# A change to a kernel

A Trainium2 kernel in raw Bass. Each change is traced through the code before it is run; then its result is given, and at the end why.

## The inputs

From the reference program:

~~~python
kernel_name = 'mk_gps_d1_gnn_r8_09e7db'
~~~

The reference program's inputs, by name, type and shape:

~~~text
x: float32 [6250, 512]
src: int32 [100000]
dst: int32 [100000]
L0_gnn_W_src: float32 [512, 512]
L0_gnn_b_src: float32 [512]
L0_gnn_W_dst: float32 [512, 512]
L0_gnn_b_dst: float32 [512]
L0_gnn_W_val: float32 [512, 512]
L0_gnn_b_val: float32 [512]
L0_gnn_attn_l: float32 [8, 64]
L0_gnn_attn_r: float32 [8, 64]
L0_mix_Wq: float32 [512, 512]
L0_mix_Wk: float32 [512, 512]
L0_mix_Wv: float32 [512, 512]
L0_mix_Wo: float32 [512, 512]
L0_mix_omega_q: float32 [64, 64]
L0_mix_omega_k: float32 [64, 64]
L0_ffn_gate_w: float32 [1, 512, 8]
L0_ffn_experts: float32 [8, 512, 512]
~~~

## The kernel

This version passes the check below. Parts that the changes do not touch are left out, as marked.

~~~python
import concourse.bass as bass
from concourse import mybir
from contextlib import ExitStack
FP32 = mybir.dt.float32
INT32 = mybir.dt.int32
BF16 = mybir.dt.bfloat16
ALU = mybir.AluOpType
ACT = mybir.ActivationFunctionType
AX = mybir.AxisListType
N, D = 6250, 512
E = 100000
H, F = 8, 64
P = 125
T = N // P
ET = E // P
KC = D // 128
GT = 2 * P
G = N // GT
C = H // 2
NCH = 16
CL = E // NCH
CT = CL // P
X = 8
CAP = N // X
SLOT = 112
XT = 7
XR = SLOT * XT
ROWS = X * XR
RING = 16
# ... lines 30 to 35 stand in the diff
MIDS = ET // TOPS
TB = 4
NB = -(-CT // TB)
# ... lines 39 to 45 left out
class Steps:
    def __init__(self, eng, sem, passed=None):
        self.passed = passed
        self.eng, self.sem, self.base, self.n, self.i, self.per = eng, sem, 0, 0, 0, 0
    def loop(self, i, per):
        if self.per == 0:
            self.base += self.n
        self.n, self.i, self.per = 0, i, per
    def end(self, trips):
        assert self.n == self.per, (self.n, self.per)
        self.base, self.n, self.i, self.per = self.base + trips * self.per, 0, 0, 0
    def done(self, ins, apart=False):
        self.n += 1
        ins.then_inc(self.sem, 1)
        self.eng.wait_ge(self.sem, self.i * self.per + self.base + self.n)
        if apart:
            self.eng.sem_inc(self.passed, 1)
def trips(eng, n, trip):
    trip(0)
    with eng.Fori(1, n) as i:
        trip(i)
def staggered(eng, stages, steps=None, per=0):
# ... lines 68 to 86 left out
def gps_layer(nc, x, srcT, dstT, dst, W_src, b_src, W_dst, b_dst, W_val, b_val, attn_l, attn_r,
              Wq, Wk, Wv, Wo, omega_q, omega_k, gate_w, experts, out):
    ctx = ExitStack()
    with ctx:
        def sb(name, shape, dt=FP32):
            return ctx.enter_context(nc.sbuf_tensor(name, shape, dt))
        def sem(name):
            return ctx.enter_context(nc.semaphore(name))
        def dram(name, shape):
            return nc.dram_tensor(name, shape, FP32, kind="Internal").ap()
        el_tab = dram("el_tab", (N, H))
# ... lines 98 to 100 left out
        er_starts = dram("er_starts", (E, H))
# ... lines 102 to 104 left out
        R1 = sb("R1", [128, 26024])
        R2 = sb("R2", [128, 16384])
        xnT_all = R1[:, 0:KC * N].rearrange("p (k n) -> p k n", k=KC)
# ... lines 108 to 113 left out
        EW = R2[0:P, 0:ET * H].rearrange("p (t h) -> p t h", h=H)
        WS = [R2[:, 6400 + 2048 * i:8448 + 2048 * i].rearrange("p (k n) -> p k n", k=KC) for i in range(4)]
        w_vg, w_k, w_v, w_q = WS
        w_o = WS[0]
        ring = R2[0:P, 6400:6400 + RING * D].rearrange("p (s n) -> p s n", s=RING)
        ELP = R2[0:P, 0:ET * H].rearrange("p (g c h) -> p g c h", c=NCH, h=H)
# ... lines 120 to 138 stand in the diff
        before = sb("before", [128, 128])
        omk = sb("omk", [128, 128])
        omq = sb("omq", [128, 128])
        half2 = sb("half2", [128, 2])
        bval = R2[0:P, 15616:16128]
        welr = R2[:, 16128:16192].rearrange("p (k n) -> p k n", k=KC)
        belr = R2[0:P, 16192:16208]
        gw = sb("gw", [128, KC, X])
        eps = sb("eps", [128, 1])
        kvb = R1[:, 25000:25512].rearrange("p (c n) -> p c n", c=C)
        kob = R1[:, 25512:26024].rearrange("p (c n) -> p c n", c=C)
        blank = R1[0:P, 25000:25000 + XW]
        accd = R2[0:P, 14592:14592 + T * H].rearrange("p (t h) -> p t h", t=T)
        kvacc = sb("kvacc", [128, 2, 258])
        hi_tab = sb("hi_tab", [1, T + 1], INT32)
# ... lines 154 to 168 stand in the diff
        ts2 = wk(3000, 1000)
        ts23 = ts2.rearrange("p (k n) -> p k n", k=KC)
        phi = wk(4000, 1024).rearrange("p (j n) -> p j n", j=2)
# ... lines 172 to 204 left out
        noff = sb("noff", [P, T])
        tb = [sb(f"tb{i}", [P, T]) for i in range(3)]
        sm = sb("sm", [P, 8, X])
        smi = sb("smi", [P, 4, X], INT32)
# ... lines 209 to 213 left out
        ps = ctx.enter_context(nc.psum_tensor("ps", [128, 8, 512], FP32))
        def two(b, rows=128):
            return ps[0:rows, b:b + 2, 0:500]
# ... lines 217 to 223 stand in the diff
            zero_written weights_kept tile_free vals_ready slots_ready onehot_free acc_free welr_ready
            xn_transposed v_ones fq_read kt_psum lq_read vg_psum v_copied fk_read fk_psum kt_copied qt_psum
            phi_ready kv_added kv_psum qt_copied fq_psum kvb_ready phiq_ready qkv_psum seg_t_psum negdst_ready
            f_psum cmp_ready hi_psum weights_ready weights_psum hi_ready msg_ready onehot_ready xT6_ready
            gate_read gate_psum xn2_ready xn2_transposed col_ready col_psum cnt_ready cnt_psum pre_ready
# ... lines 229 to 237 stand in the diff
        xm_out = [sem(f"xm_out{j}") for j in range(2)]
        gathered = [sem(f"gathered{q}") for q in range(PAIRS)]
        xs_loaded = [sem(f"xs_loaded{q}") for q in range(NX)]
        out_written = [sem(f"out_written{q}") for q in range(NX)]
        def rows(tab, t):
            return tab[bass.ds(t * P, P), :]
        block = ctx.enter_context(nc.Block())
        @block.sync
# ... lines 246 to 309 stand in the diff
                eng.dma_start(xT[b], xnT_all[:, :, bass.ds(g * GT, GT)]).then_inc(xT_loaded[b], 16)
            def store_val(g, b):
                for j in range(2):
                    eng.wait_ge(S["vg_read"], 2 * g + j + 1)
                    eng.dma_start(rows(val_tab, 2 * g + j), vout[:, j, :]).then_inc(val_written[j], 16)
            load_xT(0, 0, None)
            def zero_xs(t):
                eng.dma_start(rows(xs_tab, t), blank).then_inc(S["zero_written"], 16)
            def trip(i):
                load_xT(2 * i + 1, 1, 4 * i)
                store_val(2 * i, 0)
                zero_xs(4 * i)
                zero_xs(4 * i + 1)
                load_xT(2 * i + 2, 0, 4 * i + 2)
# ... lines 324 to 330 stand in the diff
            eng.dma_start(xs_tab[N:ROWS, :], blank[0:ROWS - N, :]).then_inc(S["zero_written"], 16)
            eng.wait_ge(S["lq_psum"], G)
# ... lines 333 to 339 stand in the diff
                    eng.wait_ge(xm_out[j], 16 * g)
                    eng.dma_start(xm[0:P, j, :], rows(x, 2 * g + j)).then_inc(xm_in[j], 16)
                for j in range(2):
                    eng.wait_ge(S["xm_ready"], 2 * g + j + 1)
                    eng.dma_start(rows(xm_tab, 2 * g + j), xm[0:P, j, :]).then_inc(xm_out[j], 16)
# ... lines 345 to 347 left out
            eng.wait_ge(S["wo_psum"], 2 * G)
# ... lines 349 to 379 left out
            for e_ in range(X):
                eng.dma_start(exp_w[:, e_, :, :], experts[e_].rearrange(wv4, p=128)).then_inc(S["experts_loaded"], 16)
            eng.wait_ge(S["scattered"], 16 * T)
            eng.wait_ge(S["x1_kept"], 16 * T)
            def trip(i):
                for m in range(2 * XT):
                    n, q, r = 2 * XT * i + m, m % NX, 2 * i + m // NX
                    eng.wait_ge(out_written[q], 16 * r)
                    eng.dma_start(xs[q], xs_tab[bass.ds(n * SLOT, SLOT), :]).then_inc(xs_loaded[q], 16)
            trips(eng, X // 2, trip)
            for q in range(NX):
                eng.wait_ge(out_written[q], 16 * X)
# ... lines 392 to 397 stand in the diff
            for t_ in (ident, halves, half2, before):
                st.done(eng.memset(t_[:, :], 0.0))
# ... lines 400 to 404 left out
            st.done(eng.affine_select(out=ident[:, :], in_=ident[:, :], compare_op=ALU.not_equal, fill=1.0, base=0,
                                      pattern=[[-1, 128]], channel_multiplier=1))
            st.done(eng.affine_select(out=before[:, :], in_=before[:, :], compare_op=ALU.is_ge, fill=1.0, base=0,
                                      pattern=[[-1, 128]], channel_multiplier=1))
            for r in range(2):
# ... lines 410 to 423 stand in the diff
                for t in range(T):
                    eng.indirect_dma_start(out=look[:, w_ * t:w_ * t + w_].bitcast(INT32), out_offset=None, in_=tab_,
# ... lines 426 to 451 stand in the diff
            st.done(eng.memset(one125[:, :], float(P)))
            st.done(eng.memset(zrow[:, :], 0.0))
# ... lines 454 to 456 left out
            eng.sem_inc(S["iota_ready"], 1)
            for j in range(2):
                eng.wait_ge(val_written[j], 16 * G)
            def gather_pair(u):
                for s in range(2):
                    eng.indirect_dma_start(out=ring[:, (2 * u + s) % RING, :], out_offset=None, in_=val_tab[:, :],
                                           in_offset=bass.IndirectOffsetOnAxis(ap=src_i[:, 2 * u + s:2 * u + s + 1], axis=0))\
# ... lines 464 to 490 left out
        def _(pe):
            pe.sem_inc(S["tile_free"], RING)
            pe.sem_inc(S["onehot_free"], 2)
            pe.sem_inc(S["acc_free"], 2)
# ... lines 495 to 529 stand in the diff
            pe.wait_ge(S["elr_ready"], G)
            pe.wait_ge(S["v_ones"], 1)
            def group(g, b, u):
                pe.wait_ge(xT_loaded[b], 16 * (u + 1))
                pe.wait_ge(S["fq_read"], g)
                for c in range(C):
                    for k in range(KC):
                        last = mm(chunk(0, c, 0, GT), w_k[:, k, 128 * c:128 * c + 128], xT[b][:, k, :], k == 0, k == KC - 1)
                last.then_inc(S["kt_psum"], 1)
                pe.wait_ge(S["lq_read"], g)
                def values(j):
                    pe.wait_ge(S["vg_read"], 2 * g + j)
                    for k in range(KC):
                        last = mm(ps[0:P, 2, :], xT[b][:, k, j * P:j * P + P], w_vg[:, k, :], k == 0, k == KC - 1)
                    last.then_inc(S["vg_psum"], 1)
                    pe.wait_ge(S["v_copied"], 2 * g + j)
                    for k in range(KC):
                        last = mm(ps[0:P, 3, :], xT[b][:, k, j * P:j * P + P], w_v[:, k, :], k == 0, k == KC - 1)
# ... lines 548 to 579 left out
            def trip(i):
                group(2 * i, 0, i)
                group(2 * i + 1, 1, i)
# ... lines 583 to 669 left out
            def trip(i):
                pe.wait_ge(S["col_ready"], i + 1)
                mm(ps[0:P, 0, 0:X], ones[0:P, 0:P], sm[:, 0, :]).then_inc(S["col_psum"], 1)
# ... lines 673 to 696 left out
            def product(n, s, e_):
                pe.wait_ge(S["xsT_copied"], n + 1)
                pe.wait_ge(S["y_ready"], max(n - 1, 0) if isinstance(n, int) else n - 1)
                for k in range(KC):
                    last = mm(ps[0:SLOT, 6 + s, :], xsT[s][:, k * SLOT:k * SLOT + SLOT],
                              exp_w[:, bass.ds(e_, 1), k, :].rearrange("p a n -> p (a n)"), k == 0, k == KC - 1)
                last.then_inc(S["y_psum"], 1)
            def trip(i, final=False):
                for m in range(2 * XT):
                    if not (final and m == 2 * XT - 1):
                        turn_xs(i * 2 * XT + m + 1, (m + 1) % 2)
                    product(i * 2 * XT + m, m % 2, 2 * i + m // XT)
# ... lines 709 to 712 left out
            trip(X // 2 - 1, True)
        @block.scalar
# ... lines 715 to 746 stand in the diff
                fn(ts, two(0), ACT.Copy, scale=SCALE).then_inc(S["kt_copied"], 1)
                fn(ts2, two(0), ACT.Square, scale=SCALE).then_inc(S["kt_copied"], 1)
                def v_copy(j):
                    act.wait_ge(S["v_psum"], 2 * g + j + 1)
                    act.wait_ge(S["kv_psum"], g)
                    fn(vext[0:P, j, :, 0:128], ps[0:P, 3, :].rearrange("p (c n) -> p c n", c=C), ACT.Copy).then_inc(S["v_copied"], 1)
                v_copy(0)
                for j in range(2):
                    act.wait_ge(S["fk_read"], 4 * g + 2 * j + 2)
                    fn(phi[0:P, j, :], phi[0:P, j, :], ACT.Exp).then_inc(S["kexp_done"], 1)
# ... lines 757 to 766 left out
            def trip(g):
                group(g)
# ... lines 769 to 796 left out
            def block_onehots(c):
                lo = act.value_load(hi_tab[0:1, bass.ds(c, 1)], min_val=0, max_val=ET // 2 - 1)
                hi = act.value_load(hi_tab[0:1, bass.ds(c + 1, 1)], min_val=0, max_val=ET // 2 - 1)
# ... lines 800 to 804 left out
                fn(iota_f[0:P, :], iota_f[0:P, :], ACT.Identity, bias=one125[0:P, :]).then_inc(S["act_step"], 1)
                act.wait_ge(S["act_step"], 2 * (hi + c) + 2 + c + 1)
# ... lines 807 to 809 left out
            def copy_sums(c, hi):
                act.wait_ge(S["onehot_free"], 2 * (hi + c) + 2 + 2)
                a = c % 2
                fn(acc[:, bass.ds(c, 1), 0:D].rearrange("p a n -> p (a n)"), ps[0:P, bass.ds(2 * a, 1), :].rearrange("p a n -> p (a n)"), ACT.Copy)\
                    .then_inc(S["block_summed"], 1)
# ... lines 815 to 821 stand in the diff
            def last_xn2(c):
                if isinstance(c, int) and c >= T - 4:
                    copy_xn2(c)
            staggered(act, ((0, lambda c: copy_sums(c, block_onehots(c))), (2, deviation2), (4, last_xn2)))
            def trip(i):
                for s in range(2):
                    n = 2 * i + s
                    act.wait_ge(S["xs_transposed"], n + 1)
                    act.wait_ge(S["y_psum"], max(n - 1, 0) if isinstance(n, int) else n - 1)
                    fn(xsT[s], ps[:, 4 + s, 0:KC * SLOT], ACT.Copy).then_inc(S["xsT_copied"], 1)
            trips(act, X * XT // 2, trip)
# ... lines 833 to 868 stand in the diff
                st.done(v.tensor_tensor(out=l3, in0=row, in1=node.unsqueeze(2).to_broadcast([P, T, n]), op=ALU.is_lt))
                st.done(v.tensor_reduce(out=out_, in_=l3, axis=AX.X, op=ALU.add))
            def look_at(n):
# ... lines 872 to 878 stand in the diff
                st.done(v.tensor_copy(slot_g[:, :], start))
                v.sem_inc(S["row_ready"], 1)
            def first_tile():
                v.wait_ge(S["looked_up"], 16 * T)
                below(look_at(MIDS), MIDS, tmp)
                st.done(v.scalar_tensor_tensor(out=start, in0=start, scalar=float(MIDS), in1=tmp, op0=ALU.mult, op1=ALU.add))
                st.done(v.tensor_scalar(start, start, -1.0, 0.0, ALU.add, ALU.max))
                st.done(v.tensor_copy(slot_g[:, :], start))
                v.sem_inc(S["row_ready"], 1)
            def first_edge():
                v.wait_ge(S["looked_up"], 32 * T)
                below(look_at(P), P, tmp)
# ... lines 891 to 900 stand in the diff
                st.done(v.scalar_tensor_tensor(out=start, in0=tmp, scalar=float(1 - NCH * CL), in1=start, op0=ALU.mult, op1=ALU.add))
# ... lines 902 to 928 stand in the diff
            def trip(g):
                st.loop(g, 3)
                def values(j):
                    v.wait_ge(S["vg_psum"], 2 * g + j + 1)
                    v.wait_ge(val_written[j], 16 * g)
                    v.tensor_tensor(out=vout[:, j, :], in0=ps[0:P, 2, :], in1=bval[:, :], op=ALU.add).then_inc(S["vg_read"], 1)
# ... lines 935 to 975 left out
            def add_x(g):
                for j in range(2):
                    v.wait_ge(S["wo_psum"], 2 * g + j + 1)
                    v.wait_ge(xm_in[j], 16 * (g + 1))
                    v.tensor_tensor(out=xm[0:P, j, :], in0=xm[0:P, j, :], in1=ps[0:P, 4 + j, :], op=ALU.add).then_inc(S["xm_ready"], 1)
# ... lines 981 to 987 left out
            add_x(G - 1)
            st.done(v.tensor_reduce(out=same[:, 0:X], in_=ident[:, :].rearrange("q (a b) -> q b a", b=X), axis=AX.X, op=ALU.add))
# ... lines 990 to 995 stand in the diff
            st.done(v.tensor_copy(scan_d, scan_m.bitcast(INT32)))
            v.sem_inc(S["dst_read"], 1)
# ... lines 998 to 1041 left out
            def messages(u):
                for s in range(2):
                    v.wait_ge(S["vals_ready"], 2 * u + s + 1)
                    r3 = ring[:, bass.ds((2 * u + s) % RING, 1), :].rearrange("p a (h f) -> p (a h) f", h=H)
                    w_ = EW[:, bass.ds(2 * u + s, 1), :].rearrange("p a h -> p (a h)").unsqueeze(2).to_broadcast([P, H, F])
                    v.tensor_tensor(out=r3, in0=r3, in1=w_, op=ALU.mult).then_inc(S["msg_ready"], 1)
            def block_messages(c):
                lo = v.value_load(hi_tab[0:1, bass.ds(c, 1)], min_val=0, max_val=ET // 2 - 1)
                hi = v.value_load(hi_tab[0:1, bass.ds(c + 1, 1)], min_val=0, max_val=ET // 2 - 1)
# ... lines 1051 to 1053 left out
            def read_gates(t):
                v.wait_ge(S["gate_psum"], t + 1)
                v.tensor_scalar(gK[:, bass.ds(t * X, X)], ps[0:P, 6, 0:X], 1e-10, None, ALU.max).then_inc(S["gate_read"], 1)
            def slot_of(t):
                return xmb[0:P, bass.ds(t % 4, 1), :].rearrange("p a n -> p (a n)")
# ... lines 1059 to 1065 stand in the diff
                    .then_inc(S["xn2_ready"], 1)
            def make_x1(t):
                v.wait_ge(S["acc_free"], t + 3)
# ... lines 1069 to 1080 left out
                v.tensor_copy(x1_row(t, D, D + 2), mv[0:P, 0, :]).then_inc(S["var_ready"], 1)
# ... lines 1082 to 1095 left out
            def trip(i):
                st.loop(i, 6)
                st.done(v.tensor_tensor(out=te(gB), in0=te(gK), in1=over_e(sa[:, :]), op=ALU.mult))
                st.done(v.tensor_reduce(out=sm[:, 0, :], in_=et(gB), axis=AX.X, op=ALU.add))
                v.sem_inc(S["col_ready"], 1)
                v.wait_ge(S["col_psum"], i + 1)
                st.done(v.reciprocal(sm[:, 2, :], ps[0:P, 0, 0:X]))
                st.done(v.tensor_tensor(out=te(gB), in0=te(gK), in1=over_t(sm[:, 2, :]), op=ALU.mult))
                st.done(v.tensor_reduce(out=sr[:, :], in_=te(gB), axis=AX.X, op=ALU.add))
                st.done(v.reciprocal(sa[:, :], sr[:, :]))
# ... lines 1106 to 1176 left out
            def trip(i, final=False):
                for m in range(2 * XT):
                    n = 2 * XT * i + m
                    if not (final and m + 2 >= 2 * XT):
                        norm_xs(n + 2, m + 2, 2 * i + (m + 2) // XT)
                    finish(n, m)
# ... lines 1183 to 1209 left out
~~~

## The check

Each version is built for the chip and then run in the instruction-level simulator with its race detector on. The run must end, and the outputs must be finite and agree with the reference within bounds. A version can fail by a data race, a semaphore race, a deadlock, NaN or inf, wrong values, a read of memory that it has not written, or a refusal by the build. The simulator fills memory that was never written with NaN and refuses most reads of bytes that still belong to an earlier tile.

## Change 1, to the kernel above

~~~diff
--- before.py
+++ after.py
@@ -30,6 +30,9 @@
 PAIRS = RING // 2
 BEHIND = 3
 LAG = 5
+NXI = 6
+LOGLAG = 2
+ERAT = 300
 XW = D + 4
 NX = XT
 TOPS = 25
@@ -120,19 +123,20 @@
         ert = R2[0:P, 8448:8448 + ET * H].rearrange("p (g c h) -> p g c h", c=NCH, h=H)
         scan_x = R2[:, 8448:8448 + CL]
         tops = R2[0:P, 14592:14592 + ET].bitcast(INT32)
-        cthr = R2[0:P, 15400:15415]
+        lt_sb = [R2[0:2 * H, 14592 + GT * s_:14592 + GT * s_ + GT] for s_ in range(2)]
         look = R2[0:P, 0:ET * H]
         exp_w = R2[:, 0:X * KC * D].rearrange("p (e k n) -> p e k n", e=X, k=KC)
-        s_wsrc = R1[:, 0:2048].rearrange("p (k n) -> p k n", k=KC)
-        s_wdst = R1[:, 2048:4096].rearrange("p (k n) -> p k n", k=KC)
-        s_prod = R1[:, 4096:6144].rearrange("p (k n) -> p k n", k=KC)
-        s_al = R1[:, 6144:6656]
-        s_ar = R1[:, 6656:7168]
-        s_bs = R1[:, 7168:7680]
-        s_bd = R1[:, 7680:8192]
+        s_wsrc = R2[:, 6400:8448].rearrange("p (k n) -> p k n", k=KC)
+        s_wdst = R2[:, 8448:10496].rearrange("p (k n) -> p k n", k=KC)
+        s_prod = R2[:, 10496:12544].rearrange("p (k n) -> p k n", k=KC)
+        s_al = R2[:, 12544:13056]
+        s_ar = R2[:, 13056:13568]
+        s_bs = R2[:, 13568:14080]
+        s_bd = R2[:, 14080:14592]
         src_i = sb("src_i", [P, ET], INT32)
         dst_i = sb("dst_i", [P, ET], INT32)
         negdst = sb("negdst", [P, ET])
+        elr_all = negdst[:, :].rearrange("p (a t h) -> p a t h", a=2, h=H)
         ident = sb("ident", [128, 128])
         ones = sb("ones", [128, 128])
         halves = sb("halves", [128, 128])
@@ -154,15 +158,13 @@
         work = sb("work", [128, 6400])
         def wk(a, n):
             return work[:, a:a + n]
-        x_in = [wk(1024 * b, 1024).rearrange("p (j n) -> p j n", j=2) for b in range(2)]
-        xn = [wk(2048 + 1024 * b, 1024).rearrange("p (j n) -> p j n", j=2) for b in range(2)]
-        elr_sb = [wk(a_, 32).rearrange("p (j n) -> p j n", j=2) for a_ in (4096, 6200)]
+        x_in = [wk(1024 * b, 1024).rearrange("p (j n) -> p j n", j=2) for b in range(NXI)]
+        ln_st6 = [wk(6144 + 12 * b, 12).rearrange("p (j n) -> p j n", j=2) for b in range(2)]
+        ln_mv = [wk(6168 + 4 * b, 4).rearrange("p (j n) -> p j n", j=2) for b in range(2)]
+        ln_std = [wk(6176 + 2 * b, 2) for b in range(2)]
+        ln_rstd = [wk(6180 + 2 * b, 2) for b in range(2)]
         st6 = wk(4128, 12).rearrange("p (j n) -> p j n", j=2)
         mv = wk(4140, 4).rearrange("p (j n) -> p j n", j=2)
-        std = wk(4144, 2)
-        rstd = wk(4146, 2)
-        xT1 = [wk(4200 + 1000 * b, 1000) for b in range(2)]
-        xT13 = [a_.rearrange("p (k n) -> p k n", k=KC) for a_ in xT1]
         xT = [wk(1000 * b, 1000).rearrange("p (k n) -> p k n", k=KC) for b in range(2)]
         ts = wk(2000, 1000)
         ts3 = ts.rearrange("p (k n) -> p k n", k=KC)
@@ -217,7 +219,7 @@
         def chunk(b, k, lo, n, rows=128):
             return ps[0:rows, b + k // 2, (k % 2) * GT + lo:(k % 2) * GT + lo + n]
         names = """elr_params omega_params xn_ready xnT_ready elr_ready idx_loaded val_params proj_params consts_ready
-            row_ready er_back elr_psum v_psum vg_read lq_psum wo_loaded er_started ert_loaded xm_ready wo_psum
+            row_ready er_tab_written er_zeroed er_ready heads_loaded heads_written el_written lt_psum lt_copied ln_var ln_std elr_psum v_psum vg_read lq_psum wo_loaded er_started ert_loaded xm_ready wo_psum
             attn_ready dst_loaded ends_ready ends_written segmax_ready sp_passed xm_back x1_ready x1_kept
             block_summed experts_loaded scattered y_ready xs_normed xs_transposed
             pool_step pool_passed tops_loaded node_ready looked_up starts_moved chunk_er logits_in iota_ready
@@ -229,9 +231,7 @@
             pre_psum gA_ready gT_psum trial_ready trial_psum xsT_copied y_psum act_step var_ready std_ready kexp_done qexp_done el_t_copied dst_read
             er_t_copied shifted dve_step dve_passed dve_misc""".split()
         S = {n: sem(n) for n in names}
-        x_loaded = [sem(f"x_loaded{b}") for b in range(2)]
-        elr_written = [sem(f"elr_written{b}") for b in range(2)]
-        xT_kept = [sem(f"xT_kept{b}") for b in range(2)]
+        x_loaded = [sem(f"x_loaded{b}") for b in range(NXI)]
         xT_loaded = [sem(f"xT_loaded{b}") for b in range(2)]
         val_written = [sem(f"val_written{j}") for j in range(2)]
         xm_in = [sem(f"xm_in{j}") for j in range(2)]
@@ -246,64 +246,41 @@
         def _(sp_):
             eng = sp_
             wv4 = "(k p) n -> p k n"
-            eng.dma_start(s_wsrc, W_src.rearrange(wv4, p=128)).then_inc(S["elr_params"], 16)
-            eng.dma_start(s_wdst, W_dst.rearrange(wv4, p=128)).then_inc(S["elr_params"], 16)
-            for d_, a_ in ((s_al, attn_l.rearrange("h f -> (h f)")), (s_ar, attn_r.rearrange("h f -> (h f)")),
-                           (s_bs, b_src), (s_bd, b_dst)):
-                eng.dma_start(d_, a_.partition_broadcast(128)).then_inc(S["elr_params"], 16)
-            with nc.allow_non_contiguous_dma(reason="small"):
-                eng.dma_start(gw[:, :, :], gate_w.rearrange("o (k p) e -> p (o k) e", p=128)).then_inc(S["omega_params"], 16)
-            def load_x(g, b, used):
-                if used is not None:
-                    eng.wait_ge(S["xn_ready"], used)
-                for j in range(2):
-                    eng.dma_start(x_in[b][0:P, j, :], rows(x, 2 * g + j)).then_inc(x_loaded[b], 16)
-            def keep_xT(g, b):
-                eng.wait_ge(S["xnT_ready"], g + 1)
-                eng.dma_start(xnT_all[:, :, bass.ds(g * GT, GT)], xT13[b]).then_inc(xT_kept[b], 16)
+            def load_x(g):
+                if g >= NXI:
+                    eng.wait_ge(S["xn_transposed"], g - NXI + 1)
+                eng.dma_start(x_in[g % NXI][0:P, :, :], x[g * GT:(g + 1) * GT, :].rearrange("(j p) n -> p j n", p=P)).then_inc(x_loaded[g % NXI], 16)
             el_v = el_tab.rearrange("(t p) h -> p t h", p=P)
             er_v = er_tab.rearrange("(t p) h -> p t h", p=P)
-            def store_logits(g, b):
+            def store_el(g):
                 eng.wait_ge(S["elr_ready"], g + 1)
-                eng.dma_start(el_v[:, bass.ds(2 * g, 2), :], elr_sb[b][0:P, :, 0:H]).then_inc(elr_written[b], 16)
-                eng.dma_start(er_v[:, bass.ds(2 * g, 2), :], elr_sb[b][0:P, :, H:2 * H]).then_inc(elr_written[b], 16)
-            load_x(0, 0, None)
-            def trip(i):
-                load_x(2 * i + 1, 1, 4 * i)
-                keep_xT(2 * i, 0)
-                if not isinstance(i, int):
-                    store_logits(2 * i - 2, 0)
-                load_x(2 * i + 2, 0, 4 * i + 2)
-                keep_xT(2 * i + 1, 1)
-                if not isinstance(i, int):
-                    store_logits(2 * i - 1, 1)
-            trip(0)
-            eng.dma_start(src_i[:, :], srcT).then_inc(S["idx_loaded"], 16)
-            eng.dma_start(dst_i[:, :], dstT).then_inc(S["idx_loaded"], 16)
-            eng.dma_start(bval[:, :], b_val.partition_broadcast(P)).then_inc(S["val_params"], 16)
-            eng.dma_start(w_vg, W_val.rearrange(wv4, p=128)).then_inc(S["val_params"], 16)
-            for w_, m_ in ((w_k, Wk), (w_v, Wv), (w_q, Wq)):
-                eng.dma_start(w_, m_.rearrange(wv4, p=128)).then_inc(S["proj_params"], 16)
-            eng.wait_ge(S["consts_ready"], 1)
-            for o_, m_ in ((omk, omega_k), (omq, omega_q)):
-                for r in range(2):
-                    eng.dma_start(o_[F * r:F * r + F, F * r:F * r + F], m_).then_inc(S["omega_params"], 16)
+                eng.dma_start(el_v[:, 2 * g:2 * g + 2, :], elr_all[:, 0, 2 * g:2 * g + 2, :]).then_inc(S["el_written"], 16)
+            for g in range(NXI):
+                load_x(g)
             with nc.allow_non_contiguous_dma(reason="32-byte rows"):
-                with eng.Fori(1, G // 2) as i:
-                    trip(i)
-                keep_xT(G - 1, 0)
-                for g in range(G - 3, G):
-                    store_logits(g, g % 2)
-                for b in range(2):
-                    eng.wait_ge(elr_written[b], 32 * (G // 2 + 1 - b))
-                eng.wait_ge(S["row_ready"], 4)
-                eng.dma_start(look[:, 0:T * H].rearrange("p (t h) -> p t h", h=H), er_v).then_inc(S["er_back"], 16)
-                eng.dma_start(smi[0:NCH, 0, 0:1], dst.rearrange("(c r) -> c r", c=NCH)[:, 0:1]).then_inc(S["er_back"], 16)
-            for b in range(2):
-                eng.wait_ge(xT_kept[b], 16 * (G // 2 + 1 - b))
-            eng.wait_ge(S["elr_psum"], G)
-            for b in range(2):
-                eng.wait_ge(elr_written[b], 32 * (G // 2 + 1 - b))
+                for g in range(G):
+                    if g + NXI < G:
+                        load_x(g + NXI)
+                    if g >= LOGLAG + 1:
+                        store_el(g - LOGLAG - 1)
+                    if g == 10:
+                        eng.wait_ge(S["consts_ready"], 2)
+                        eng.dma_start(er_starts.rearrange("(p a r) h -> p a (r h)", p=P, a=16),
+                                      blank[:, 0:400].unsqueeze(1).to_broadcast([P, 16, 400])).then_inc(S["er_zeroed"], 16)
+                        eng.wait_ge(S["welr_ready"], 1)
+                        eng.dma_start(w_k, Wk.rearrange(wv4, p=128)).then_inc(S["proj_params"], 16)
+                    if g == 13:
+                        eng.dma_start(w_vg, W_val.rearrange(wv4, p=128)).then_inc(S["val_params"], 16)
+                        eng.dma_start(bval[:, :], b_val.partition_broadcast(P)).then_inc(S["val_params"], 16)
+                        for o_, m_ in ((omk, omega_k), (omq, omega_q)):
+                            for r in range(2):
+                                eng.dma_start(o_[F * r:F * r + F, F * r:F * r + F], m_).then_inc(S["omega_params"], 16)
+                    if g == 16:
+                        for w_, m_ in ((w_v, Wv), (w_q, Wq)):
+                            eng.dma_start(w_, m_.rearrange(wv4, p=128)).then_inc(S["proj_params"], 16)
+                for g in range(G - LOGLAG - 1, G):
+                    store_el(g)
+            eng.wait_ge(S["xnT_ready"], G)
             def load_xT(g, b, used):
                 if used is not None:
                     eng.wait_ge(S["v_psum"], used)
@@ -324,7 +301,12 @@
                 store_val(2 * i + 1, 1)
                 zero_xs(4 * i + 2)
                 zero_xs(4 * i + 3)
-            trips(eng, G // 2, trip)
+            trip(0)
+            eng.wait_ge(S["er_ready"], 1)
+            with nc.allow_non_contiguous_dma(reason="32-byte rows"):
+                eng.dma_start(er_v, elr_all[:, 1, :, :]).then_inc(S["er_tab_written"], 16)
+            with eng.Fori(1, G // 2) as i:
+                trip(i)
             store_val(G - 1, 0)
             for t in range(T - 2, T):
                 zero_xs(t)
@@ -333,7 +315,10 @@
             eng.dma_start(w_o, Wo.rearrange(wv4, p=128)).then_inc(S["wo_loaded"], 16)
             for j in range(2):
                 eng.wait_ge(val_written[j], 16 * G)
-            eng.wait_ge(S["er_started"], 16 * (T + 1))
+            eng.wait_ge(S["er_started"], 16 * T)
+            eng.wait_ge(S["chunk_er"], 16)
+            eng.dma_start(er_starts[0:NCH, :], sm[0:NCH, 0, :]).then_inc(S["heads_written"], 16)
+            eng.wait_ge(S["heads_written"], 16)
             eng.dma_start(R2[0:P, 8448:8448 + ET * H], er_starts.rearrange("(p r) h -> p (r h)", p=P)).then_inc(S["ert_loaded"], 16)
             def trip(g):
                 for j in range(2):
@@ -392,6 +377,10 @@
         @block.gpsimd
         def _(eng):
             st = Steps(eng, S["pool_step"], S["pool_passed"])
+            node, start, nxt = noff[:, :], tb[0][:, :], tb[1][:, :]
+            st.done(eng.iota(node, pattern=[[P, T]], base=0, channel_multiplier=1, allow_small_or_imprecise_dtypes=True))
+            st.done(eng.memset(nxt, float(E)))
+            eng.sem_inc(S["node_ready"], 1)
             for t_ in (omk, omq):
                 st.done(eng.memset(t_[:, :], 0.0))
             eng.sem_inc(S["consts_ready"], 1)
@@ -410,14 +399,6 @@
                 st.done(eng.memset(halves[F * r:F * r + F, F * r:F * r + F], 1.0))
                 st.done(eng.memset(half2[F * r:F * r + F, r:r + 1], 1.0))
             eng.sem_inc(S["consts_ready"], 1)
-            node, start, nxt = noff[:, :], tb[0][:, :], tb[1][:, :]
-            eng.dma_start(tops, dstT[0, :].partition_broadcast(P)).then_inc(S["tops_loaded"], 16)
-            st.done(eng.memset(look, 0.0))
-            eng.dma_start(er_starts.rearrange("(p r) h -> p (r h)", p=P), look).then_inc(S["tops_loaded"], 16)
-            st.done(eng.iota(node, pattern=[[P, T]], base=0, channel_multiplier=1, allow_small_or_imprecise_dtypes=True))
-            st.done(eng.memset(nxt, float(E)))
-            st.done(eng.iota(cthr, pattern=[[CL, NCH - 1]], base=CL, channel_multiplier=0, allow_small_or_imprecise_dtypes=True))
-            eng.sem_inc(S["node_ready"], 1)
             for n, tab_ in enumerate((dstT[0:1, :].rearrange("o (a b) -> (o a) b", b=MIDS), dst.rearrange("(a b) -> a b", b=P))):
                 w_ = tab_.shape[1]
                 eng.wait_ge(S["row_ready"], n + 1)
@@ -426,26 +407,29 @@
                                            in_offset=bass.IndirectOffsetOnAxis(ap=slot_g[:, t:t + 1], axis=0)).then_inc(S["looked_up"], 16)
             eng.wait_ge(S["row_ready"], 3)
             eng.dma_start(start_tab, start).then_inc(S["starts_moved"], 16)
+            eng.wait_ge(S["el_written"], 16 * G)
+            eng.wait_ge(S["idx_loaded"], 32)
+            def gather_logits(lo, hi):
+                for t in range(lo, hi):
+                    eng.indirect_dma_start(out=ELP[:, t % CT, t // CT, :], out_offset=None, in_=el_tab[:, :],
+                                           in_offset=bass.IndirectOffsetOnAxis(ap=src_i[:, t:t + 1], axis=0)).then_inc(S["logits_in"], 16)
+            gather_logits(0, 4)
             eng.wait_ge(S["starts_moved"], 16)
             eng.dma_start(nxt[0:P - 1, :], start_tab[1:P, :]).then_inc(S["starts_moved"], 16)
             eng.dma_start(nxt[P - 1:P, 0:T - 1], start_tab[0:1, 1:T]).then_inc(S["starts_moved"], 16)
-            eng.wait_ge(S["row_ready"], 4)
-            eng.wait_ge(S["er_back"], 32)
+            gather_logits(4, ERAT)
+            eng.wait_ge(S["er_tab_written"], 16)
+            eng.wait_ge(S["heads_loaded"], 16)
             eng.indirect_dma_start(out=sm[0:NCH, 0, :], out_offset=None, in_=er_tab[:, :],
                                    in_offset=bass.IndirectOffsetOnAxis(ap=smi[0:NCH, 0, 0:1], axis=0)).then_inc(S["chunk_er"], 16)
+            eng.wait_ge(S["er_zeroed"], 16)
+            eng.wait_ge(S["row_ready"], 4)
+            eng.wait_ge(S["er_ready"], 1)
             for t in range(T):
                 eng.indirect_dma_start(out=er_starts[:, :], out_offset=bass.IndirectOffsetOnAxis(ap=slot_s[:, t:t + 1], axis=0),
-                                       in_=look[:, t * H:t * H + H], in_offset=None,
+                                       in_=elr_all[:, 1, t, :], in_offset=None,
                                        bounds_check=E - 1, oob_is_err=False).then_inc(S["er_started"], 16)
-            eng.wait_ge(S["chunk_er"], 16)
-            eng.wait_ge(S["er_started"], 16 * T)
-            eng.dma_start(er_starts[0:NCH, :], sm[0:NCH, 0, :]).then_inc(S["er_started"], 16)
-            eng.wait_ge(S["idx_loaded"], 32)
-            for b in range(2):
-                eng.wait_ge(xT_kept[b], 16 * (G // 2 + 1 - b))
-            for t in range(ET):
-                eng.indirect_dma_start(out=ELP[:, t % CT, t // CT, :], out_offset=None, in_=el_tab[:, :],
-                                       in_offset=bass.IndirectOffsetOnAxis(ap=src_i[:, t:t + 1], axis=0)).then_inc(S["logits_in"], 16)
+            gather_logits(ERAT, ET)
             eng.wait_ge(S["xm_ready"], 2 * G)
             eng.wait_ge(S["wo_psum"], 2 * G)
             st.done(eng.iota(iota_f[0:P, :], pattern=[[1, P]], base=0, channel_multiplier=0, allow_small_or_imprecise_dtypes=True))
@@ -495,35 +479,47 @@
             def mm(o, l, r, start=True, stop=True):
                 return pe.matmul(o, l, r, start=start, stop=stop)
             pe.wait_ge(S["consts_ready"], 2)
-            pe.wait_ge(S["welr_ready"], 1)
-            def logits(g, b):
-                pe.wait_ge(S["xnT_ready"], g + 1)
-                pe.wait_ge(S["elr_ready"], g)
-                for j in range(2):
-                    for k in range(KC):
-                        last = mm(ps[0:P, 4, 16 * j:16 * j + 16], xT13[b][:, k, j * P:j * P + P], welr[:, k, :], k == 0, k == KC - 1)
-                last.then_inc(S["elr_psum"], 1)
-            def turn(g, b, copied):
-                if copied is not None:
-                    pe.wait_ge(S["xnT_ready"], copied)
+            def turn(g, s):
+                if not isinstance(g, int) or g >= 2:
+                    pe.wait_ge(S["xnT_ready"], g - 1)
                 for j in range(2):
                     pe.wait_ge(S["xn_ready"], 2 * g + j + 1)
                     for k in range(KC):
-                        last = pe.transpose(chunk(2 * b, k, j * P, P), xn[b][0:P, j, 128 * k:128 * k + 128], ident[0:P, 0:P])
-                    last.then_inc(S["xn_transposed"], 1)
-            turn(0, 0, None)
-            turn(1, 1, None)
-            logits(0, 0)
+                        last = pe.transpose(chunk(2 * (s % 2), k, j * P, P), x_in[s][0:P, j, 128 * k:128 * k + 128], ident[0:P, 0:P])
+                last.then_inc(S["xn_transposed"], 1)
+            def logits(g, s):
+                pe.wait_ge(S["xnT_ready"], g + 1)
+                if not isinstance(g, int) or g >= 2:
+                    pe.wait_ge(S["lt_copied"], g - 1)
+                if isinstance(g, int) and g == 0:
+                    pe.wait_ge(S["welr_ready"], 1)
+                for k in range(KC):
+                    last = mm(ps[0:2 * H, 4 + s, 0:GT], welr[:, k, :], xnT_all[:, k, bass.ds(g * GT, GT)], k == 0, k == KC - 1)
+                last.then_inc(S["lt_psum"], 1)
+            def turn_back(g, s):
+                pe.wait_ge(S["lt_copied"], g + 1)
+                if not isinstance(g, int) or g >= 2:
+                    pe.wait_ge(S["elr_ready"], g - 1)
+                for j in range(2):
+                    last = pe.transpose(ps[0:P, 6, 32 * s + 16 * j:32 * s + 16 * j + 16], lt_sb[s][:, j * P:j * P + P], ident[0:2 * H, 0:2 * H])
+                last.then_inc(S["elr_psum"], 1)
             def trip(i):
-                turn(2 * i, 0, 2 * i - 1)
-                logits(2 * i - 1, 1)
-                turn(2 * i + 1, 1, 2 * i)
-                logits(2 * i, 0)
-            with pe.Fori(1, G // 2) as i:
+                for b in range(NXI):
+                    g = NXI * i + b
+                    turn(g, b)
+                    if not isinstance(g, int) or g >= 1:
+                        logits(g - 1, (b - 1) % 2)
+                    if not isinstance(g, int) or g >= 2:
+                        turn_back(g - 2, b % 2)
+            trip(0)
+            with pe.Fori(1, G // NXI) as i:
                 trip(i)
-            turn(G - 1, 0, G - 2)
+            turn(G - 1, 0)
             logits(G - 2, 1)
+            turn_back(G - 3, 0)
             logits(G - 1, 0)
+            turn_back(G - 2, 1)
+            turn_back(G - 1, 0)
             pe.wait_ge(S["val_params"], 32)
             pe.wait_ge(S["proj_params"], 48)
             pe.wait_ge(S["omega_params"], 80)
@@ -715,32 +711,54 @@
         def _(act):
             st = Steps(act, S["act_step"])
             fn = act.activation
+            wv4 = "(k p) n -> p k n"
+            act.dma_start(tops, dstT[0, :].partition_broadcast(P)).then_inc(S["tops_loaded"], 16)
+            act.dma_start(s_wsrc, W_src.rearrange(wv4, p=128)).then_inc(S["elr_params"], 16)
+            act.dma_start(s_wdst, W_dst.rearrange(wv4, p=128)).then_inc(S["elr_params"], 16)
+            for d_, a_ in ((s_al, attn_l.rearrange("h f -> (h f)")), (s_ar, attn_r.rearrange("h f -> (h f)")),
+                           (s_bs, b_src), (s_bd, b_dst)):
+                act.dma_start(d_, a_.partition_broadcast(128)).then_inc(S["elr_params"], 16)
+            act.dma_start(src_i[:, :], srcT).then_inc(S["idx_loaded"], 16)
+            act.dma_start(dst_i[:, :], dstT).then_inc(S["idx_loaded"], 16)
+            with nc.allow_non_contiguous_dma(reason="small"):
+                act.dma_start(gw[:, :, :], gate_w.rearrange("o (k p) e -> p (o k) e", p=128)).then_inc(S["omega_params"], 16)
+                act.dma_start(smi[0:NCH, 0, 0:1], dst.rearrange("(c r) -> c r", c=NCH)[:, 0:1]).then_inc(S["heads_loaded"], 16)
             act.wait_ge(S["consts_ready"], 2)
-            def deviation(g):
-                for j in range(2):
-                    act.wait_ge(S["var_ready"], 2 * g + j + 1)
-                    fn(std[0:P, j:j + 1], mv[0:P, j, 1:2], ACT.Sqrt, bias=eps[0:P, :]).then_inc(S["std_ready"], 1)
-            def copy_xT(g, b, kept):
-                act.wait_ge(S["xn_transposed"], 2 * g + 2)
-                if kept is not None:
-                    act.wait_ge(xT_kept[b], 16 * kept)
-                    act.wait_ge(S["elr_psum"], 2 * kept - 1 + b)
-                fn(xT1[b], two(2 * b), ACT.Copy).then_inc(S["xnT_ready"], 1)
-            deviation(0)
-            copy_xT(0, 0, None)
-            deviation(1)
-            copy_xT(1, 1, None)
-            deviation(2)
-            with act.Fori(1, G // 2) as i:
-                copy_xT(2 * i, 0, i)
-                deviation(2 * i + 1)
-                copy_xT(2 * i + 1, 1, i)
-                deviation(2 * i + 2)
-            copy_xT(G - 1, 0, G // 2)
-            for b in range(2):
-                act.wait_ge(elr_written[b], 32 * (G // 2 + 1 - b))
-            for b in range(2):
-                act.wait_ge(xT_kept[b], 16 * (G // 2 + 1 - b))
+            def deviation(g, s):
+                act.wait_ge(S["ln_var"], g + 1)
+                fn(ln_std[s][0:P, :], ln_mv[s][0:P, :, 1], ACT.Sqrt, bias=eps[0:P, :]).then_inc(S["ln_std"], 1)
+            def copy_xT(g, s):
+                act.wait_ge(S["xn_transposed"], g + 1)
+                fn(xnT_all[:, :, bass.ds(g * GT, GT)].rearrange("p (b q) n -> p b q n", q=2),
+                   two(2 * s).rearrange("p b (q n) -> p b q n", q=2), ACT.Copy).then_inc(S["xnT_ready"], 1)
+            def copy_lt(g, s):
+                act.wait_ge(S["lt_psum"], g + 1)
+                if not isinstance(g, int) or g >= 2:
+                    act.wait_ge(S["elr_psum"], g - 1)
+                fn(lt_sb[s], ps[0:2 * H, 4 + s, 0:GT], ACT.Copy).then_inc(S["lt_copied"], 1)
+            def copy_logits(g, s):
+                act.wait_ge(S["elr_psum"], g + 1)
+                fn(elr_all[:, :, bass.ds(2 * g, 2), :], ps[0:P, 6, 32 * s:32 * s + 32].rearrange("p (j a h) -> p a j h", j=2, a=2), ACT.Copy)\
+                    .then_inc(S["elr_ready"], 1)
+            def trip(i):
+                for b in range(NXI):
+                    g = NXI * i + b
+                    deviation(g + 1, (b + 1) % 2)
+                    copy_xT(g, b % 2)
+                    if not isinstance(g, int) or g >= 1:
+                        copy_lt(g - 1, (b - 1) % 2)
+                    if not isinstance(g, int) or g >= 2:
+                        copy_logits(g - 2, b % 2)
+            deviation(0, 0)
+            trip(0)
+            with act.Fori(1, G // NXI) as i:
+                trip(i)
+            copy_xT(G - 1, 0)
+            copy_lt(G - 2, 1)
+            copy_logits(G - 3, 0)
+            copy_lt(G - 1, 0)
+            copy_logits(G - 2, 1)
+            copy_logits(G - 1, 0)
             def group(g):
                 act.wait_ge(S["kt_psum"], g + 1)
                 act.wait_ge(S["phiq_ready"], g)
@@ -815,7 +833,7 @@
                 fn(accd[:, bass.ds(c, 1), :].rearrange("p a n -> p (a n)"), ps[0:P, bass.ds(2 * a + 1, 1), 0:H].rearrange("p a n -> p (a n)"), ACT.Copy)\
                     .then_inc(S["acc_free"], 1)
             def deviation2(t):
-                act.wait_ge(S["var_ready"], T + t + 1)
+                act.wait_ge(S["var_ready"], t + 1)
                 fn(stds[0:P, bass.ds(t % 2, 1)], acc[:, bass.ds(t, 1), D + 1:D + 2].rearrange("p a n -> p (a n)"), ACT.Sqrt, bias=eps[0:P, :])\
                     .then_inc(S["std_ready"], 1)
             onehots(0, 0)
@@ -833,36 +851,6 @@
         @block.vector
         def _(v):
             st = Steps(v, S["dve_step"], S["dve_passed"])
-            v.wait_ge(S["elr_params"], 96)
-            for w_, a_, o_ in ((s_wsrc, s_al, 0), (s_wdst, s_ar, H)):
-                st.done(v.tensor_tensor(out=s_prod, in0=w_, in1=a_.unsqueeze(1).to_broadcast([128, KC, D]), op=ALU.mult))
-                st.done(v.tensor_reduce(out=welr[:, :, o_:o_ + H], in_=s_prod.rearrange("p k (h f) -> p k h f", h=H), axis=AX.X, op=ALU.add))
-            for b_, a_, o_ in ((s_bs, s_al, 0), (s_bd, s_ar, H)):
-                st.done(v.tensor_tensor(out=b_, in0=b_, in1=a_, op=ALU.mult))
-                st.done(v.tensor_reduce(out=belr[:, o_:o_ + H], in_=b_[0:P, :].rearrange("p (h f) -> p h f", h=H), axis=AX.X, op=ALU.add))
-            v.sem_inc(S["welr_ready"], 1)
-            def norm(g, b, u):
-                v.wait_ge(x_loaded[b], 32 * (u + 1))
-                for j in range(2):
-                    st.done(v.bn_stats(out=st6[0:P, j, :], in_=x_in[b][0:P, j, :]), apart=True)
-                    v.bn_aggr(out=mv[0:P, j, :], in_=st6[0:P, j, :]).then_inc(S["var_ready"], 1)
-                for j in range(2):
-                    v.wait_ge(S["std_ready"], 2 * g + j + 1)
-                    st.done(v.reciprocal(rstd[0:P, j:j + 1], std[0:P, j:j + 1]))
-                    v.tensor_scalar(xn[b][0:P, j, :], x_in[b][0:P, j, :], mv[0:P, j, 0:1], rstd[0:P, j:j + 1], ALU.subtract, ALU.mult)\
-                        .then_inc(S["xn_ready"], 1)
-            def add_bias(g, b, u):
-                v.wait_ge(S["elr_psum"], g + 1)
-                v.wait_ge(elr_written[b], 32 * u)
-                v.tensor_tensor(out=elr_sb[b][0:P, :, :], in0=ps[0:P, 4, 0:32].rearrange("p (j n) -> p j n", j=2),
-                                in1=belr[:, :].unsqueeze(1).to_broadcast([P, 2, 2 * H]), op=ALU.add).then_inc(S["elr_ready"], 1)
-            def trip(i):
-                st.loop(i, 8)
-                for b in range(2):
-                    v.wait_ge(S["xn_transposed"], 4 * i)
-                    norm(2 * i + b, b, i)
-                    if not isinstance(i, int) or i > 0:
-                        add_bias(2 * i + b - 2, b, i - 1)
             node, start, nxt, tmp = noff[:, :], tb[0][:, :], tb[1][:, :], tb[2][:, :]
             def below(row, n, out_):
                 l3 = look[:, 0:T * n].rearrange("p (t n) -> p t n", n=n)
@@ -872,7 +860,7 @@
                 return look[:, 0:T * n].bitcast(INT32).rearrange("p (t n) -> p t n", n=n)
             def first_top():
                 v.wait_ge(S["node_ready"], 1)
-                v.wait_ge(S["tops_loaded"], 32)
+                v.wait_ge(S["tops_loaded"], 16)
                 top_row = tops.rearrange("p (a b) -> p a b", b=MIDS)[:, :, 0]
                 below(top_row.unsqueeze(1).to_broadcast([P, T, TOPS]), TOPS, start)
                 st.done(v.tensor_scalar(start, start, -1.0, 0.0, ALU.add, ALU.max))
@@ -891,10 +879,9 @@
                 st.done(v.scalar_tensor_tensor(out=start, in0=start, scalar=float(P), in1=tmp, op0=ALU.mult, op1=ALU.add))
                 v.sem_inc(S["row_ready"], 1)
             def first_row():
-                c3 = look[:, 0:T * (NCH - 1)].rearrange("p (t n) -> p t n", n=NCH - 1)
-                st.done(v.tensor_tensor(out=c3, in0=start.unsqueeze(2).to_broadcast([P, T, NCH - 1]),
-                                        in1=cthr.unsqueeze(1).to_broadcast([P, T, NCH - 1]), op=ALU.is_ge))
-                st.done(v.tensor_reduce(out=tmp, in_=c3, axis=AX.X, op=ALU.add))
+                st.done(v.tensor_scalar(tmp, start, float(CL), None, ALU.is_ge))
+                for c in range(2, NCH):
+                    st.done(v.scalar_tensor_tensor(out=tmp, in0=start, scalar=float(c * CL), in1=tmp, op0=ALU.is_ge, op1=ALU.add))
                 v.wait_ge(S["starts_moved"], 48)
                 st.done(v.tensor_tensor(out=nxt, in0=start, in1=nxt, op=ALU.is_lt))
                 st.done(v.tensor_scalar(start, start, float(NCH), float(-E), ALU.mult, ALU.add))
@@ -902,27 +889,57 @@
                 st.done(v.tensor_tensor(out=start, in0=start, in1=nxt, op=ALU.mult))
                 st.done(v.tensor_scalar(slot_s[:, :], start, float(E), None, ALU.add))
                 v.sem_inc(S["row_ready"], 1)
+            def stats(g, b, u):
+                v.wait_ge(x_loaded[b % NXI], 16 * (u + 1))
+                for j in range(2):
+                    st.done(v.bn_stats(out=ln_st6[b % 2][0:P, j, :], in_=x_in[b % NXI][0:P, j, :]), apart=True)
+                    last = v.bn_aggr(out=ln_mv[b % 2][0:P, j, :], in_=ln_st6[b % 2][0:P, j, :])
+                last.then_inc(S["ln_var"], 1)
+            def norm(g, b):
+                s_ = b % 2
+                v.wait_ge(S["ln_std"], g + 1)
+                st.done(v.reciprocal(ln_rstd[s_][0:P, :], ln_std[s_][0:P, :]))
+                for j in range(2):
+                    x_ = x_in[b][0:P, j, :]
+                    v.tensor_scalar(x_, x_, ln_mv[s_][0:P, j, 0:1], ln_rstd[s_][0:P, j:j + 1], ALU.subtract, ALU.mult)\
+                        .then_inc(S["xn_ready"], 1)
+            def fold_logit_weights():
+                v.wait_ge(S["elr_params"], 96)
+                for w_, a_, o_ in ((s_wsrc, s_al, 0), (s_wdst, s_ar, H)):
+                    st.done(v.tensor_tensor(out=s_prod, in0=w_, in1=a_.unsqueeze(1).to_broadcast([128, KC, D]), op=ALU.mult))
+                    st.done(v.tensor_reduce(out=welr[:, :, o_:o_ + H], in_=s_prod.rearrange("p k (h f) -> p k h f", h=H), axis=AX.X, op=ALU.add))
+                for b_, a_, o_ in ((s_bs, s_al, 0), (s_bd, s_ar, H)):
+                    st.done(v.tensor_tensor(out=b_, in0=b_, in1=a_, op=ALU.mult))
+                    st.done(v.tensor_reduce(out=belr[:, o_:o_ + H], in_=b_[0:P, :].rearrange("p (h f) -> p h f", h=H), axis=AX.X, op=ALU.add))
+                st.done(v.tensor_tensor(out=belr[:, 0:H], in0=belr[:, 0:H], in1=belr[:, H:2 * H], op=ALU.add))
+                v.sem_inc(S["welr_ready"], 1)
+            def add_bias():
+                v.wait_ge(S["elr_ready"], G)
+                er_ = elr_all[:, 1, :, :]
+                v.tensor_tensor(out=er_, in0=er_, in1=belr[:, 0:H].unsqueeze(1).to_broadcast([P, T, H]), op=ALU.add).then_inc(S["er_ready"], 1)
+            def trip(i):
+                if not isinstance(i, int):
+                    st.loop(i, 3 * NXI)
+                for b in range(NXI):
+                    g = NXI * i + b
+                    stats(g + 1, b + 1, i + (b + 1) // NXI)
+                    norm(g, b)
+                    if isinstance(g, int) and g == 1:
+                        fold_logit_weights()
+            first_top()
+            stats(0, 0, 0)
             trip(0)
-            st.end(1)
-            first_top()
-            st.n -= 8
-            trip(1)
-            st.end(2)
-            for step_, lo_, hi_ in ((first_tile, 2, 6), (first_edge, 6, 11), (first_row, 11, G // 2)):
-                st.n -= 8 * lo_
-                with v.Fori(lo_, hi_) as i:
-                    trip(i)
-                st.end(hi_)
-                step_()
-            v.wait_ge(S["xn_transposed"], 2 * G - 2)
-            norm(G - 1, 0, G // 2)
-            for g in range(G - 3, G):
-                add_bias(g, g % 2, g // 2)
-            for b in range(2):
-                v.wait_ge(elr_written[b], 32 * (G // 2 + 1 - b))
-            v.wait_ge(S["elr_psum"], G)
-            for b in range(2):
-                v.wait_ge(xT_kept[b], 16 * (G // 2 + 1 - b))
+            st.n -= 3 * NXI
+            with v.Fori(1, G // NXI - 1) as i:
+                trip(i)
+            st.end(G // NXI - 1)
+            first_tile()
+            trip(G // NXI - 1)
+            norm(G - 1, 0)
+            add_bias()
+            first_edge()
+            first_row()
+            v.wait_ge(S["xn_transposed"], G)
             v.memset(vext[:, :, :, 128:129], 1.0).then_inc(S["v_ones"], 1)
             v.wait_ge(S["val_params"], 32)
             v.wait_ge(S["consts_ready"], 2)
@@ -990,6 +1007,8 @@
             for a_ in (8, 16, 32, 64):
                 st.done(v.tensor_copy(same[:, a_:2 * a_], same[:, 0:a_]))
             v.wait_ge(S["idx_loaded"], 32)
+            v.wait_ge(S["er_started"], 16 * T)
+            v.wait_ge(S["er_tab_written"], 16)
             st.done(v.tensor_scalar(negdst[:, :], dst_i[:, :], -1.0, None, ALU.mult))
             v.sem_inc(S["negdst_ready"], 1)
             v.wait_ge(S["dst_loaded"], 16 * NCH)
@@ -1059,7 +1078,7 @@
             def x1_row(t, lo, hi):
                 return acc[:, bass.ds(t, 1), lo:hi].rearrange("p a n -> p (a n)")
             def norm_x1(t):
-                v.wait_ge(S["std_ready"], T + t + 1)
+                v.wait_ge(S["std_ready"], t + 1)
                 st.done(v.reciprocal(x1_row(t, D + 1, D + 2), stds[0:P, bass.ds(t % 2, 1)]))
                 v.wait_ge(S["xn2_transposed"], t)
                 v.tensor_scalar(xn2b[0:P, :], x1_row(t, 0, D), x1_row(t, D, D + 1), x1_row(t, D + 1, D + 2), ALU.subtract, ALU.mult)\
~~~

### Trace

1. Hunks in order.
- Constants NXI=6, LOGLAG=2, ERAT=300. G=25, T=50, GT=250, so G//NXI=4.
- R2 layout: `lt_sb` at 14592 and 14842, staging weights moved to 6400..14592, `elr_all` aliased on `negdst`.
- work: six `x_in` slots, `ln_*` at 6144..6184.
- Semaphores: per-j layer-norm ones dropped, new ones for lt, el, er and heads.
- Sync: six-deep loads, el stores, er_starts zeroing, late weights, er_tab store, head write.
- Pool: node constants first, logits gathers split at 4 and 300, scatter from `elr_all`.
- PE: logits transposed in banks 4/5, `turn_back` in bank 6.
- ACT: parameter DMAs, four copies per group.
- DVE: in-place norm, folding at g=1, one bias add, thresholds by constants, later waits before `negdst`.

2. Does `lt_sb` destroy `tops`? Both start at 14592. `first_top()` precedes `stats(0, 0, 0)` on DVE, and its reductions end in `st.done`. `copy_lt(0)` needs lt_psum, which needs transposes, which need xn_ready from later DVE work. Ordered.

3. Do late weights hit the staging? s_wsrc, s_wdst, s_prod and the four vectors fill 6400..14592, exactly w_vg, w_k, w_v, w_q. Sync loads w_k after `eng.wait_ge(S["welr_ready"], 1)`, and the other weights follow in its program. The fold waits every DVE step before that increment. proj_params reaches 48, val_params 32, omega_params 16+64=80. Closed.

4. DVE step count. Each group has two `done` in stats and one in norm, so 18 per trip. `trip(0)` also runs nine fold steps. `st.n -= 18`, then loop i=1 adds 18 back; Fori(1,3) covers i=1,2; `st.end(3)` adds 54. Correct. `trip(3)` ends with stats(24, slot 0, u=4), expecting 80; loads 0,6,12,18,24 give 80. `norm(24,0)` expects ln_std 25, and ACT's loop reaches deviation(24) at g=23.

5. Could x_in be reloaded early? load_x(6) waits xn_transposed 1, which follows norm(0) and all reads of slot 0. x_loaded[0] cannot reach 32 ambiguously. Statistics slots: deviation(g+2) follows stats(g+2), issued after norm(g), whose reciprocal was waited. Fine.

6. Transposes: turn(g) waits xnT_ready g-1, so the copy of g-2 has left banks 2*(g%2) and its neighbour. For g=2, copy 0 is done, while copy 1 reads banks 2,3 and turn(2) writes 0,1. Separate banks.

7. logits(g') writes bank 4+g'%2 after lt_copied g'-1, so copy_lt(g'-2) is done; copy_lt(g'-1) reads the other bank. `lt_sb[s]` is rewritten after elr_psum g-1, hence after turn_back(g-2). Both clean. Operand shapes fit: 16-row output, 128x16 stationary, identity 16x16.

8. turn_back uses `ps[0:P, 6, 32 * s + 16 * j:...]`: both slots lie in bank 6. Is ACT's read of one slot ordered with PE's write of the other? turn_back(h) waits lt_copied h+1 and elr_ready h-1, so only copy_logits(0..h-2) is known done. copy_logits(h-1) reads bank 6 in the other 32 columns. ACT's order at g = h+1 is copy_lt(h), then copy_logits(h-1).
With h=3: at g=4 ACT issues copy_lt(3), then copy_logits(2) reading columns 0..31. PE's turn_back(3) needs lt_copied 4 and elr_ready 2, both true when copy_lt(3) ends, and writes columns 32..63. copy_logits(2) needs elr_psum 3, already given by turn_back(2). One event releases both.

9. Does another PE wait close it? Before turn_back(3), PE ran turn(5) (xnT_ready 4, xn_ready 12) and logits(4) (xnT_ready 5, lt_copied 3). xn_ready 12 goes back to deviation(5), and xnT_ready 5 to copy_xT(4), both issued on ACT before copy_logits(2). None follows copy_logits(2). In the drain turn_back(24) waits elr_ready 23, so copy_logits(23) is likewise unordered. The Trainium skill's PSUM page says a TensorE write and a ScalarE read in one bank and quadrant collide, even at disjoint columns, and asks for semaphores per bank. Partitions 0..124 are shared, so the bank access stays open in every middle trip.

10. er path: copy_logits writes both halves of `elr_all`; add_bias waits elr_ready 25 and edits half 1; sync's er_tab store and Pool's scatter wait er_ready. Dropping el's bias and adding both biases to er keeps el+er; the consuming lines are left out. `negdst` is overwritten after er_started 800 and er_tab_written 16, and Pool waited el_written 400 before that scatter. Closed.

11. `look` and ELP share R2 0..6400. gather_logits starts after row_ready 3, when first_edge finished reading; first_row no longer uses look. The 15 comparisons against c*CL equal the old cthr row. er_starts is zeroed by 125*16*400 = 800000 elements and scattered after er_zeroed. The memset of `blank` lies in left-out lines.

12. Cycle check: first_row waits starts_moved 48; Pool supplies it after el_written, which sync finishes before its value loop. Sync's er_ready wait comes after trip(0) of values, and DVE passes add_bias before first_edge without needing it. Head write waits chunk_er and er_started, both on Pool. No cycle.

13. Forecast: counts, aliases and waits hold, except bank 6, where a PE transpose and an ACT copy are released by the same copy_lt and nothing orders them. They touch disjoint columns, so numbers would come out right; a bank-level conflict is the expected report. Should disjoint columns not be reported, the riskiest access would be the `negdst` overwrite, closed by the er_started wait.

Verdict before the run: it fails with a data race (chance of passing: 39 in 100).

### Result

The version failed with a data race.

~~~text
PsumBankConflict: PSUM bank conflict (core 0): PE WRITE(ps) and the earlier Activation READ(ps) both use PSUM bank 6, partitions 0-31, and nothing orders them: the earlier instruction is Activation instruction #21 and engine PE is only synchronized with Activation instructions through #20.
Prior Instruction I-10532 : ACT Activation wait:S[elr_psum]>=1 out=[dt.float32@negdst_set:[[800, 125], [400, 2], [1, 16]]] in=[dt.float32@ps_set+3072:[[4096, 125], [8, 2], [16, 2], [1, 8]], 0, 1, 0] func=ActivationFunctionType.Copy  update:S[elr_ready]++1
Current Instruction I-7651 :  PE Matmult wait:S[lt_copied]>=2 out=[dt.float32@ps_set+3104:[[4096, 125], [1, 16]]] in=[dt.float32@ident_set:[[128, 16], [1, 16]], dt.float32@R2_set+14842:[[16384, 16], [1, 125]]] start_tensor_calc=True stop_tensor_calc=True is_transpose=True tile_size=(32, 128) tile_position=(0, 0) 
~~~

## Trying a fix

Step 8 found this. PE's write at `ps_set+3104` (6*512+32) with `lt_copied]>=2` is `turn_back(1, 1)`, in bank 6; Activation #21 at +3072, waiting for `elr_psum]>=1`, is `copy_logits(0, 0)`, beyond PE's sync through #20. Giving each slot its own bank makes the existing `elr_ready` wait sufficient.

~~~diff
--- before.py
+++ after.py
@@ -502,5 +502,5 @@
                     pe.wait_ge(S["elr_ready"], g - 1)
                 for j in range(2):
-                    last = pe.transpose(ps[0:P, 6, 32 * s + 16 * j:32 * s + 16 * j + 16], lt_sb[s][:, j * P:j * P + P], ident[0:2 * H, 0:2 * H])
+                    last = pe.transpose(ps[0:P, 6 + s, 16 * j:16 * j + 16], lt_sb[s][:, j * P:j * P + P], ident[0:2 * H, 0:2 * H])
                 last.then_inc(S["elr_psum"], 1)
             def trip(i):
@@ -739,5 +739,5 @@
             def copy_logits(g, s):
                 act.wait_ge(S["elr_psum"], g + 1)
-                fn(elr_all[:, :, bass.ds(2 * g, 2), :], ps[0:P, 6, 32 * s:32 * s + 32].rearrange("p (j a h) -> p a j h", j=2, a=2), ACT.Copy)\
+                fn(elr_all[:, :, bass.ds(2 * g, 2), :], ps[0:P, 6 + s, 0:32].rearrange("p (j a h) -> p a j h", j=2, a=2), ACT.Copy)\
                     .then_inc(S["elr_ready"], 1)
             def trip(i):
~~~

Even groups use bank 6 and odd groups bank 7. `turn_back(g)` already waits for `elr_ready` g-1, which covers `copy_logits(g-2)`, the last reader of its bank. Banks 0 to 5 serve the transposes and `lt`, and PE waits for `elr_ready` G before its next phase, so bank 7 is free. No count changes. The main risk is a second fault hidden until now, such as the zeroing read of `blank` against a later writer in left-out lines. Chance of passing: 77 in 100.

The patched version passed the check.

The run confirms that the patched version passes the check; it was not run on a chip. The patch cures the fault and adds no wait. It gives up no overlap or part of the change, and takes bank 7, idle in this phase. The pass reports nothing on the forecast's risk at `blank`, a guess at left-out lines. The drain calls the same two functions, so no printed place is left to mend.

## Why change 1 failed

By the Trainium skill's PSUM page, TensorE and ScalarE must be kept in order per bank and quadrant, disjoint columns included. Before the change one bank held the result, and `pe.wait_ge(S["elr_ready"], g)` put every write after the last group's reader. The new `g - 1` allows one group more in flight, which is right only when each slot has its own bank. On a chip an overlap would raise an error, and readers would mostly get wrong data (not run).

The trace in hindsight. The forecast was right, by the real cause. Steps 8 and 9 decided it. They worked h=3; the check met the same pair first at h=1, where the `elr_ready` wait is absent. Step 8's "already given" and "One event releases both", and step 13's "released by the same copy_lt", say more than the waits show: `turn_back(2)` follows `logits(3)` on PE, so `copy_lt(3)` may end before it; the missing order does not depend on this.

Step 1 misnames two items. The semaphores dropped are `er_back`, `elr_written` and `xT_kept`, while `var_ready` and `std_ready` stay; and ACT runs three copies and one Sqrt per group, not four copies.

Step 13 is false for the chip: "so numbers would come out right". The PSUM page says colliding readers mostly get wrong data, disjoint columns included; what values the simulator would give is not shown.

The result settles step 13's doubt whether disjoint columns are reported. The patched version keeps what steps 2 to 7 and 10 to 12 rest on, since it only moves the PSUM slots in `turn_back` and `copy_logits`, so the check accepts that code. Step 11 leaves the memset of `blank`, and step 10 the consumers of the logits, to left-out lines.

To carry over. When a change double-buffers a PSUM result between TensorE and ScalarE or VectorE, check that the slots lie in different banks, or that each write waits for the latest read anywhere in that bank and quadrant; disjoint columns do not separate them.
